# First version of a raw-semaphore DLRM tower: gathered embeddings, bilinear pair interactions in split float32r, and a three-layer MLP

A Trainium2 kernel in raw Bass, reviewed for correctness before it was run.

## The reference

~~~python
import numpy as np
import jax
import jax.numpy as jnp
def _softmax(x, axis=-1):
    return jax.nn.softmax(x, axis=axis)
def _gelu(x):
    return jax.nn.gelu(x, approximate=True)
def _silu(x):
    return jax.nn.silu(x)
def _sigmoid(x):
    return jax.nn.sigmoid(x)
def _layernorm(x, axis=-1, eps=1e-05):
    m = jnp.mean(x, axis=axis, keepdims=True)
    v = jnp.var(x, axis=axis, keepdims=True)
    return (x - m) / jnp.sqrt(v + eps)
def _scatter_add(tgt, idx, src, axis=0):
    return tgt.at[idx].add(src)
def _segment_sum(src, seg, n):
    return jax.ops.segment_sum(src, seg, n)
kernel_name = 'mk_dlrm_tower_d1_rec_r8_250044'
def setup_inputs(seed: int=0):
    np.random.seed(seed)
    _w = jnp.asarray
    def _rec_inputs():
        import jax
        import jax.numpy as jnp
        _tk = jax.random.key(seed)
        dense_ctx = jax.random.normal(jax.random.fold_in(_tk, 190), (2048, 16), jnp.float32)
        ids = jnp.stack([jax.random.randint(jax.random.fold_in(_tk, 200 + f), (2048,), 0, v, jnp.int32) for f, v in enumerate([1250, 1250, 12500, 12500, 1000, 1250, 1000, 125000, 125000, 1250, 12500, 1000, 125000, 1250, 125000, 12500, 125000, 1000, 1250, 12500, 1000, 1250, 1250, 1000, 1250, 1250, 12500, 1000, 125000, 12500, 12500, 1000, 1250, 1000, 1250, 1000, 12500, 1000, 1250, 12500])], axis=1)
        tbl_0 = 0.05 * jax.random.normal(jax.random.fold_in(_tk, 500 + 0), (1250, 32), jnp.float32)
        tbl_1 = 0.05 * jax.random.normal(jax.random.fold_in(_tk, 500 + 1), (1250, 32), jnp.float32)
        tbl_2 = 0.05 * jax.random.normal(jax.random.fold_in(_tk, 500 + 2), (12500, 32), jnp.float32)
        tbl_3 = 0.05 * jax.random.normal(jax.random.fold_in(_tk, 500 + 3), (12500, 32), jnp.float32)
        tbl_4 = 0.05 * jax.random.normal(jax.random.fold_in(_tk, 500 + 4), (1000, 32), jnp.float32)
        tbl_5 = 0.05 * jax.random.normal(jax.random.fold_in(_tk, 500 + 5), (1250, 32), jnp.float32)
        tbl_6 = 0.05 * jax.random.normal(jax.random.fold_in(_tk, 500 + 6), (1000, 32), jnp.float32)
        tbl_7 = 0.05 * jax.random.normal(jax.random.fold_in(_tk, 500 + 7), (125000, 32), jnp.float32)
        tbl_8 = 0.05 * jax.random.normal(jax.random.fold_in(_tk, 500 + 8), (125000, 32), jnp.float32)
        tbl_9 = 0.05 * jax.random.normal(jax.random.fold_in(_tk, 500 + 9), (1250, 32), jnp.float32)
        tbl_10 = 0.05 * jax.random.normal(jax.random.fold_in(_tk, 500 + 10), (12500, 32), jnp.float32)
        tbl_11 = 0.05 * jax.random.normal(jax.random.fold_in(_tk, 500 + 11), (1000, 32), jnp.float32)
        tbl_12 = 0.05 * jax.random.normal(jax.random.fold_in(_tk, 500 + 12), (125000, 32), jnp.float32)
        tbl_13 = 0.05 * jax.random.normal(jax.random.fold_in(_tk, 500 + 13), (1250, 32), jnp.float32)
        tbl_14 = 0.05 * jax.random.normal(jax.random.fold_in(_tk, 500 + 14), (125000, 32), jnp.float32)
        tbl_15 = 0.05 * jax.random.normal(jax.random.fold_in(_tk, 500 + 15), (12500, 32), jnp.float32)
        tbl_16 = 0.05 * jax.random.normal(jax.random.fold_in(_tk, 500 + 16), (125000, 32), jnp.float32)
        tbl_17 = 0.05 * jax.random.normal(jax.random.fold_in(_tk, 500 + 17), (1000, 32), jnp.float32)
        tbl_18 = 0.05 * jax.random.normal(jax.random.fold_in(_tk, 500 + 18), (1250, 32), jnp.float32)
        tbl_19 = 0.05 * jax.random.normal(jax.random.fold_in(_tk, 500 + 19), (12500, 32), jnp.float32)
        tbl_20 = 0.05 * jax.random.normal(jax.random.fold_in(_tk, 500 + 20), (1000, 32), jnp.float32)
        tbl_21 = 0.05 * jax.random.normal(jax.random.fold_in(_tk, 500 + 21), (1250, 32), jnp.float32)
        tbl_22 = 0.05 * jax.random.normal(jax.random.fold_in(_tk, 500 + 22), (1250, 32), jnp.float32)
        tbl_23 = 0.05 * jax.random.normal(jax.random.fold_in(_tk, 500 + 23), (1000, 32), jnp.float32)
        tbl_24 = 0.05 * jax.random.normal(jax.random.fold_in(_tk, 500 + 24), (1250, 32), jnp.float32)
        tbl_25 = 0.05 * jax.random.normal(jax.random.fold_in(_tk, 500 + 25), (1250, 32), jnp.float32)
        tbl_26 = 0.05 * jax.random.normal(jax.random.fold_in(_tk, 500 + 26), (12500, 32), jnp.float32)
        tbl_27 = 0.05 * jax.random.normal(jax.random.fold_in(_tk, 500 + 27), (1000, 32), jnp.float32)
        tbl_28 = 0.05 * jax.random.normal(jax.random.fold_in(_tk, 500 + 28), (125000, 32), jnp.float32)
        tbl_29 = 0.05 * jax.random.normal(jax.random.fold_in(_tk, 500 + 29), (12500, 32), jnp.float32)
        tbl_30 = 0.05 * jax.random.normal(jax.random.fold_in(_tk, 500 + 30), (12500, 32), jnp.float32)
        tbl_31 = 0.05 * jax.random.normal(jax.random.fold_in(_tk, 500 + 31), (1000, 32), jnp.float32)
        tbl_32 = 0.05 * jax.random.normal(jax.random.fold_in(_tk, 500 + 32), (1250, 32), jnp.float32)
        tbl_33 = 0.05 * jax.random.normal(jax.random.fold_in(_tk, 500 + 33), (1000, 32), jnp.float32)
        tbl_34 = 0.05 * jax.random.normal(jax.random.fold_in(_tk, 500 + 34), (1250, 32), jnp.float32)
        tbl_35 = 0.05 * jax.random.normal(jax.random.fold_in(_tk, 500 + 35), (1000, 32), jnp.float32)
        tbl_36 = 0.05 * jax.random.normal(jax.random.fold_in(_tk, 500 + 36), (12500, 32), jnp.float32)
        tbl_37 = 0.05 * jax.random.normal(jax.random.fold_in(_tk, 500 + 37), (1000, 32), jnp.float32)
        tbl_38 = 0.05 * jax.random.normal(jax.random.fold_in(_tk, 500 + 38), (1250, 32), jnp.float32)
        tbl_39 = 0.05 * jax.random.normal(jax.random.fold_in(_tk, 500 + 39), (12500, 32), jnp.float32)
        _rk = jax.random.fold_in(_tk, 7)
        W_top1 = 0.0354441 * jax.random.normal(jax.random.fold_in(_tk, 801), (796, 512), jnp.float32)
        W_top2 = 0.0441942 * jax.random.normal(jax.random.fold_in(_tk, 802), (512, 256), jnp.float32)
        W_top3 = 0.0625 * jax.random.normal(jax.random.fold_in(_tk, 803), (256, 1), jnp.float32)
        b_top1 = jnp.zeros((512,), jnp.float32)
        b_top2 = jnp.zeros((256,), jnp.float32)
        return (dense_ctx, ids, tbl_0, tbl_1, tbl_2, tbl_3, tbl_4, tbl_5, tbl_6, tbl_7, tbl_8, tbl_9, tbl_10, tbl_11, tbl_12, tbl_13, tbl_14, tbl_15, tbl_16, tbl_17, tbl_18, tbl_19, tbl_20, tbl_21, tbl_22, tbl_23, tbl_24, tbl_25, tbl_26, tbl_27, tbl_28, tbl_29, tbl_30, tbl_31, tbl_32, tbl_33, tbl_34, tbl_35, tbl_36, tbl_37, tbl_38, tbl_39, W_top1, b_top1, W_top2, b_top2, W_top3)
    dense_ctx, ids, tbl_0, tbl_1, tbl_2, tbl_3, tbl_4, tbl_5, tbl_6, tbl_7, tbl_8, tbl_9, tbl_10, tbl_11, tbl_12, tbl_13, tbl_14, tbl_15, tbl_16, tbl_17, tbl_18, tbl_19, tbl_20, tbl_21, tbl_22, tbl_23, tbl_24, tbl_25, tbl_26, tbl_27, tbl_28, tbl_29, tbl_30, tbl_31, tbl_32, tbl_33, tbl_34, tbl_35, tbl_36, tbl_37, tbl_38, tbl_39, W_top1, b_top1, W_top2, b_top2, W_top3 = _rec_inputs()
    def _L0_rec_setup():
        import jax, jax.numpy as jnp
        import numpy as np
        NUM_FIELDS = 40
        _I_IDX, _J_IDX = np.triu_indices(NUM_FIELDS, k=1)
        key = jax.random.key(seed)
        k1, k2 = jax.random.split(key)
        batch, num_fields, embed_dim = (1024, NUM_FIELDS, 32)
        num_interactions = num_fields * (num_fields - 1) // 2
        embeddings = jax.random.normal(k1, (batch, num_fields, embed_dim), dtype=jnp.float32)
        W = jax.random.normal(k2, (num_interactions, embed_dim, embed_dim), dtype=jnp.float32)
        return {'embeddings': embeddings, 'W': W}
    _L0_rec_all = _L0_rec_setup()
    _L0_rec_in = {k: v for k, v in _L0_rec_all.items() if k in ('W',)}
    del _L0_rec_all
    return {'dense_ctx': dense_ctx, 'ids': ids, 'tbl_0': tbl_0, 'tbl_1': tbl_1, 'tbl_2': tbl_2, 'tbl_3': tbl_3, 'tbl_4': tbl_4, 'tbl_5': tbl_5, 'tbl_6': tbl_6, 'tbl_7': tbl_7, 'tbl_8': tbl_8, 'tbl_9': tbl_9, 'tbl_10': tbl_10, 'tbl_11': tbl_11, 'tbl_12': tbl_12, 'tbl_13': tbl_13, 'tbl_14': tbl_14, 'tbl_15': tbl_15, 'tbl_16': tbl_16, 'tbl_17': tbl_17, 'tbl_18': tbl_18, 'tbl_19': tbl_19, 'tbl_20': tbl_20, 'tbl_21': tbl_21, 'tbl_22': tbl_22, 'tbl_23': tbl_23, 'tbl_24': tbl_24, 'tbl_25': tbl_25, 'tbl_26': tbl_26, 'tbl_27': tbl_27, 'tbl_28': tbl_28, 'tbl_29': tbl_29, 'tbl_30': tbl_30, 'tbl_31': tbl_31, 'tbl_32': tbl_32, 'tbl_33': tbl_33, 'tbl_34': tbl_34, 'tbl_35': tbl_35, 'tbl_36': tbl_36, 'tbl_37': tbl_37, 'tbl_38': tbl_38, 'tbl_39': tbl_39, 'W_top1': W_top1, 'b_top1': b_top1, 'W_top2': W_top2, 'b_top2': b_top2, 'W_top3': W_top3, 'L0_rec_W': _L0_rec_in['W']}
def reference(dense_ctx, ids, tbl_0, tbl_1, tbl_2, tbl_3, tbl_4, tbl_5, tbl_6, tbl_7, tbl_8, tbl_9, tbl_10, tbl_11, tbl_12, tbl_13, tbl_14, tbl_15, tbl_16, tbl_17, tbl_18, tbl_19, tbl_20, tbl_21, tbl_22, tbl_23, tbl_24, tbl_25, tbl_26, tbl_27, tbl_28, tbl_29, tbl_30, tbl_31, tbl_32, tbl_33, tbl_34, tbl_35, tbl_36, tbl_37, tbl_38, tbl_39, W_top1, b_top1, W_top2, b_top2, W_top3, L0_rec_W):
    import jax
    import jax.numpy as jnp
    def _L0_rec_ref(embeddings, W):
        import jax, jax.numpy as jnp
        import numpy as np
        NUM_FIELDS = 40
        _I_IDX, _J_IDX = np.triu_indices(NUM_FIELDS, k=1)
        vi = embeddings[:, _I_IDX, :]
        vj = embeddings[:, _J_IDX, :]
        return jnp.einsum('bke,kef,bkf->bk', vi, W, vj)
    e = jnp.stack([tbl_0[ids[:, 0]], tbl_1[ids[:, 1]], tbl_2[ids[:, 2]], tbl_3[ids[:, 3]], tbl_4[ids[:, 4]], tbl_5[ids[:, 5]], tbl_6[ids[:, 6]], tbl_7[ids[:, 7]], tbl_8[ids[:, 8]], tbl_9[ids[:, 9]], tbl_10[ids[:, 10]], tbl_11[ids[:, 11]], tbl_12[ids[:, 12]], tbl_13[ids[:, 13]], tbl_14[ids[:, 14]], tbl_15[ids[:, 15]], tbl_16[ids[:, 16]], tbl_17[ids[:, 17]], tbl_18[ids[:, 18]], tbl_19[ids[:, 19]], tbl_20[ids[:, 20]], tbl_21[ids[:, 21]], tbl_22[ids[:, 22]], tbl_23[ids[:, 23]], tbl_24[ids[:, 24]], tbl_25[ids[:, 25]], tbl_26[ids[:, 26]], tbl_27[ids[:, 27]], tbl_28[ids[:, 28]], tbl_29[ids[:, 29]], tbl_30[ids[:, 30]], tbl_31[ids[:, 31]], tbl_32[ids[:, 32]], tbl_33[ids[:, 33]], tbl_34[ids[:, 34]], tbl_35[ids[:, 35]], tbl_36[ids[:, 36]], tbl_37[ids[:, 37]], tbl_38[ids[:, 38]], tbl_39[ids[:, 39]]], axis=1)
    z = _L0_rec_ref(e, L0_rec_W)
    z = z.reshape(z.shape[0], -1)
    h = jnp.concatenate([z, dense_ctx], axis=1)
    h = jnp.maximum(h @ W_top1 + b_top1, 0.0)
    h = jnp.maximum(h @ W_top2 + b_top2, 0.0)
    y = h @ W_top3
    return y
_drawn_inputs = setup_inputs
def setup_inputs(seed=0):
    import zlib
    import numpy as np
    out = dict(_drawn_inputs(seed))
    spreads = {'b_top1': (0.0, 0.1), 'b_top2': (0.0, 0.1)}
    factors = {}
    for name, (base, spread) in spreads.items():
        noise = np.random.default_rng([zlib.crc32(name.encode()), seed]).standard_normal(out[name].shape)
        drawn = base * np.exp(spread * noise) if base else spread * noise
        out[name] = jnp.asarray(drawn.astype(out[name].dtype))
    for name, factor in factors.items():
        out[name] = (out[name] * factor).astype(out[name].dtype)
    return out
~~~

## The kernel

A first version; none has passed the check yet.

The kernel gathers 40 embedding fields for 512 rows at a time and computes all 780 bilinear interactions. Each weight and each embedding is split into a float32r high part and a float32r remainder, stacked over the 128 contraction rows, so one fast matmul gives a near-fp32 product. VectorE multiplies the result by the other embedding, a sliding block of ones sums over the embedding dimension into packed z rows, and z with the dense features feeds the MLP. ScalarE, VectorE and TensorE follow one static step list inside a four-trip loop, ordered by hand-placed counting semaphores, and staging and hidden activations share the memory of buffers that are idle at the time.

~~~python
from contextlib import ExitStack
import concourse.bass as bass
from concourse import mybir
F32 = mybir.dt.float32
F32R = mybir.dt.float32r
I32 = mybir.dt.int32
U32 = mybir.dt.uint32
ALU = mybir.AluOpType
ACT = mybir.ActivationFunctionType
P = 128
BATCH, FIELDS, E, DENSE = 2048, 40, 32, 16
H1, H2 = 512, 256
B = 512
GROUPS = BATCH // B
ROW_TILES = B // P
FPC = P // E
CHUNKS = FIELDS // FPC
def first_field(c, c_i):
    return 1 if c_i == c else 0
UNITS = [(c, jj, c_i) for c in range(CHUNKS) for c_i in range(c + 1) for jj in range(first_field(c, c_i), FPC)]
N_UNITS = len(UNITS)
PAIRS = []
for _c in range(CHUNKS):
    for _ci in range(_c + 1):
        _n = UNITS.index((_c, first_field(_c, _ci), _ci))
        _left = FPC - first_field(_c, _ci)
        while _left:
            PAIRS.append((_n, min(2, _left)))
            _n, _left = _n + PAIRS[-1][1], _left - PAIRS[-1][1]
N_PAIRS = len(PAIRS)
SLOTS = 3
PAIRS_UP = -(-N_PAIRS // SLOTS) * SLOTS
Z_UNITS = P // FPC
TILE_PAIRS = [[]]
for _p, (_n, _count) in enumerate(PAIRS):
    if sum(PAIRS[q][1] for q in TILE_PAIRS[-1]) + _count > Z_UNITS:
        TILE_PAIRS.append([])
    TILE_PAIRS[-1].append(_p)
Z_TILES = len(TILE_PAIRS)
Z_LAST = Z_TILES - 1
TILE_STARTS = [tile[0] for tile in TILE_PAIRS]
TILE_ENDS = [tile[-1] for tile in TILE_PAIRS]
def z_place(n):
    t = sum(PAIRS[p][0] <= n for p in TILE_STARTS) - 1
    quads = 3 if t == Z_LAST else 4
    pos, quad = divmod(n - PAIRS[TILE_STARTS[t]][0], quads)
    assert pos < E // FPC
    return t, quad, pos
GATHER_SLOTS = 5
TURN_IDS = GATHER_SLOTS * FPC * ROW_TILES
FILLS = FPC + 1
GROUP_FILLS = CHUNKS * FILLS + 1
W_COLS = N_UNITS * P
W_PIECES = 10
PIECE = W_COLS // W_PIECES
STAGES = 3
def group_steps():
    steps = [("split", 0)] + [("fill", 0, f) for f in range(FILLS)]
    pair, waiting = 0, []
    for c in range(CHUNKS):
        for c_i in range(c + 1):
            if c + 1 < CHUNKS and c_i == max(0, c - FILLS):
                steps.append(("split", c + 1))
            mine = [pair, pair + 1]
            pair += 2
            steps += [("multiply", p) for p in mine]
            steps += [("add", p) for p in waiting]
            waiting = mine
            if c + 1 < CHUNKS:
                steps += [("fill", c + 1, f) for f in range(FILLS) if c_i == max(0, c - FILLS + 1 + f)]
    steps += [("add", p) for p in waiting]
    return steps
STEPS = group_steps()
def dlrm_kernel(nc, tables, ids, dense_t, w_int, w1, b1, w2, b2, w3, out):
    with ExitStack() as ctx:
        def sb(name, shape, dt=F32):
            return ctx.enter_context(nc.sbuf_tensor(name, shape, dt))
        def psum(name, shape):
            return ctx.enter_context(nc.psum_tensor(name, shape, F32))
        def sem(name):
            return ctx.enter_context(nc.semaphore(name))
        w_parts = sb("w_parts", [P, W_COLS], F32R)
        ej_parts = sb("ej_parts", [P, 2, FPC, B], F32R)
        e_t = sb("e_t", [P, CHUNKS, B])
        prod = sb("prod", [P, SLOTS, 2, B])
        z_t = sb("z_t", [P, Z_TILES, B])
        w1_sb = sb("w1_sb", [P, Z_TILES, H1])
        w2_sb = sb("w2_sb", [P, H1 // P, H2])
        w3_sb = sb("w3_sb", [P, H2 // P])
        b1_sb = sb("b1_sb", [P, H1 // P])
        b2_sb = sb("b2_sb", [P, H2 // P])
        rows = sb("rows", [P, GATHER_SLOTS, ROW_TILES * FPC, E])
        parts = sb("parts", [P, ROW_TILES * FPC, 2, 2, E], F32R)
        ids_all = sb("ids_all", [P, GROUPS * ROW_TILES * FIELDS], I32)
        ids_now = sb("ids_now", [P, ROW_TILES * FIELDS], I32)
        eye = sb("eye", [P, P])
        eye_r = sb("eye_r", [P, P], F32R)
        ones = sb("ones", [P, 2 * E - FPC])
        y_sb = sb("y_sb", [P, GROUPS * ROW_TILES])
        prod_flat = prod[:].rearrange("p s u b -> p (s u b)")
        h1_sb = prod_flat[:, 0:H1 // P * B].rearrange("p (m b) -> p m b", b=B)
        h2_sb = prod_flat[:, H1 // P * B:(H1 + H2) // P * B].rearrange("p (m b) -> p m b", b=B)
        y_rows = prod_flat[0:GROUPS * ROW_TILES, 0:P]
        stages = [prod_flat[:, 0:PIECE], z_t[:].rearrange("p t b -> p (t b)")[:, 0:PIECE],
                  e_t[:].rearrange("p c b -> p (c b)")[:, 0:PIECE]]
        u_ps = psum("u_ps", [P, 2 * SLOTS, B])
        z_ps = psum("z_ps", [P, B])
        turn_ps = psum("turn_ps", [P, B])
        s_ids = sem("s_ids")
        s_ids_now = sem("s_ids_now")
        s_blank = sem("s_blank")
        s_const = sem("s_const")
        s_ones_blank = sem("s_ones_blank")
        s_ones = sem("s_ones")
        s_eye_r = sem("s_eye_r")
        s_stage = [sem(f"s_stage{i}") for i in range(STAGES)]
        s_w_high = sem("s_w_high")
        s_w_split = sem("s_w_split")
        s_mlp_w = sem("s_mlp_w")
        s_z_blank = sem("s_z_blank")
        s_dense = sem("s_dense")
        s_rows = [sem(f"s_rows{i}") for i in range(GATHER_SLOTS)]
        s_slot_open = sem("s_slot_open")
        s_high = sem("s_high")
        s_low = sem("s_low")
        s_filled = sem("s_filled")
        s_drained = sem("s_drained")
        s_u = sem("s_u")
        s_prod = sem("s_prod")
        s_added = sem("s_added")
        s_z_out = sem("s_z_out")
        s_h1 = sem("s_h1")
        s_h1_relu = sem("s_h1_relu")
        s_h2 = sem("s_h2")
        s_h2_relu = sem("s_h2_relu")
        s_y_turned = sem("s_y_turned")
        s_y_rows = sem("s_y_rows")
        s_out = sem("s_out")
        N_M1, N_M2 = H1 // P, H2 // P
        block = ctx.enter_context(nc.Block())
        @block.sync
        def _(sp):
            sp.dma_start(ids_all[:], ids).then_inc(s_ids, 16)
            for q in range(W_PIECES):
                if q >= STAGES:
                    sp.wait_ge(s_w_split, q - STAGES + 1)
                for r in range(P // E):
                    sp.dma_start(stages[q % STAGES][E * r:E * r + E, :],
                                 w_int[:, PIECE * q:PIECE * (q + 1)]).then_inc(s_stage[q % STAGES], 16)
            sp.dma_start(w1_sb[:], w1).then_inc(s_mlp_w, 16)
            sp.dma_start(w2_sb[:], w2).then_inc(s_mlp_w, 16)
            sp.dma_start(w3_sb[:], w3).then_inc(s_mlp_w, 16)
            sp.dma_start(b1_sb[:], b1).then_inc(s_mlp_w, 16)
            sp.dma_start(b2_sb[:], b2).then_inc(s_mlp_w, 16)
            sp.wait_ge(s_z_blank, 1)
            dense_rows = z_t[3 * E:3 * E + DENSE, Z_LAST, :]
            sp.dma_start(dense_rows, dense_t[:, 0:B]).then_inc(s_dense, 16)
            with sp.Fori(1, GROUPS) as g:
                sp.wait_ge(s_h1, g * N_M1)
                sp.dma_start(dense_rows, dense_t[:, bass.ds(g * B, B)]).then_inc(s_dense, 16)
            sp.wait_ge(s_y_rows, 1)
            sp.dma_start(out, y_rows).then_inc(s_out, 16)
            sp.wait_ge(s_out, 16)
        @block.gpsimd
        def _(pool):
            pool.memset(eye[:], 0.0).then_inc(s_blank, 1)
            pool.wait_ge(s_blank, 1)
            pool.affine_select(out=eye[:], in_=eye[:], compare_op=ALU.not_equal, fill=1.0, base=0,
                               pattern=[[-1, P]], channel_multiplier=1).then_inc(s_const, 1)
            pool.wait_ge(s_ids, 16)
            with pool.Fori(0, GROUPS) as g:
                for c in range(CHUNKS):
                    turn, slot = divmod(c, GATHER_SLOTS)
                    if slot == 0:
                        pool.tensor_copy(ids_now[:, turn * TURN_IDS:(turn + 1) * TURN_IDS],
                                         ids_all[:, bass.ds(g * (ROW_TILES * FIELDS) + turn * TURN_IDS, TURN_IDS)]
                                         ).then_inc(s_ids_now, 1)
                        pool.wait_ge(s_ids_now, g * (CHUNKS // GATHER_SLOTS) + (turn + 1))
                    if c >= GATHER_SLOTS:
                        pool.wait_ge(s_filled, g * GROUP_FILLS + (GROUP_FILLS + (c - GATHER_SLOTS + 1) * FILLS))
                    else:
                        pool.wait_ge(s_filled, g * GROUP_FILLS + (c + CHUNKS - GATHER_SLOTS + 1) * FILLS)
                    pool.sem_inc(s_slot_open, 1)
                    for f in range(FPC):
                        for t in range(ROW_TILES):
                            at = (FPC * c + f) * ROW_TILES + t
                            pool.indirect_dma_start(
                                out=rows[:, slot, t * FPC + f, :], out_offset=None, in_=tables[FPC * c + f],
                                in_offset=bass.IndirectOffsetOnAxis(ap=ids_now[:, at:at + 1].bitcast(U32), axis=0),
                            ).then_inc(s_rows[slot], 16)
        @block.scalar
        def _(act):
            act.sem_inc(s_drained, 1)
            act.sem_inc(s_z_out, 1)
            act.wait_ge(s_const, 1)
            act.copy(eye_r[:], eye[:]).then_inc(s_eye_r, 1)
            for q in range(W_PIECES):
                act.wait_ge(s_stage[q % STAGES], 16 * (P // E) * (q // STAGES + 1))
                act.copy(w_parts[:, PIECE * q:PIECE * (q + 1)], stages[q % STAGES]).then_inc(s_w_high, 1)
            act.wait_ge(s_mlp_w, 5 * 16)
            with act.Fori(0, GROUPS) as g:
                for step in STEPS:
                    if step[0] == "split":
                        _, c = step
                        turn, slot = divmod(c, GATHER_SLOTS)
                        act.wait_ge(s_rows[slot], g * (16 * ROW_TILES * FPC * (CHUNKS // GATHER_SLOTS))
                                    + 16 * ROW_TILES * FPC * (turn + 1))
                        twice = rows[:, slot].unsqueeze(2).to_broadcast([P, ROW_TILES * FPC, 2, E])
                        act.copy(parts[:, :, :, 0, :], twice).then_inc(s_high, 1)
                    if step[0] == "fill":
                        _, c, f = step
                        act.wait_ge(s_filled, g * GROUP_FILLS + (GROUP_FILLS + c * FILLS + f + 1))
                        dst = ej_parts[:, c % 2, f, :] if f < FPC else e_t[:, c, :]
                        act.copy(dst, turn_ps[:]).then_inc(s_drained, 1)
                    if step[0] == "add":
                        p = step[1]
                        if p in TILE_ENDS:
                            t = TILE_ENDS.index(p)
                            top = 3 * E if t == Z_LAST else P
                            act.wait_ge(s_added, g * PAIRS_UP + (SLOTS + p + 1))
                            act.copy(z_t[0:top, t, :], z_ps[0:top, :]).then_inc(s_z_out, 1)
                for m in range(N_M1):
                    act.wait_ge(s_h1, g * N_M1 + (m + 1))
                    act.activation(h1_sb[:, m, :], u_ps[:, m, :], ACT.Relu, bias=b1_sb[:, m:m + 1]
                                   ).then_inc(s_h1_relu, 1)
                for m in range(N_M2):
                    act.wait_ge(s_h2, g * N_M2 + (m + 1))
                    act.activation(h2_sb[:, m, :], u_ps[:, N_M1 + m, :], ACT.Relu, bias=b2_sb[:, m:m + 1]
                                   ).then_inc(s_h2_relu, 1)
                act.wait_ge(s_filled, g * GROUP_FILLS + 2 * GROUP_FILLS)
                act.copy(y_sb[:, bass.ds(g * ROW_TILES, ROW_TILES)], turn_ps[:, 0:ROW_TILES]).then_inc(s_drained, 1)
            act.wait_ge(s_y_turned, 1)
            act.copy(y_rows, turn_ps[0:GROUPS * ROW_TILES, 0:P]).then_inc(s_y_rows, 1)
        @block.vector
        def _(dve):
            dve.sem_inc(s_prod, SLOTS)
            dve.memset(ones[:], 0.0).then_inc(s_ones_blank, 1)
            dve.wait_ge(s_ones_blank, 1)
            for m in range(FPC):
                dve.memset(ones[E * m:E * m + E, E - FPC + m:E - FPC + m + 1], 1.0).then_inc(s_ones, 1)
            dve.memset(z_t[3 * E:P, Z_LAST, :], 0.0).then_inc(s_z_blank, 1)
            half = slice(P // 2, P)
            for q in range(W_PIECES):
                dve.wait_ge(s_w_high, q + 1)
                w_q = w_parts[half, PIECE * q:PIECE * (q + 1)]
                dve.tensor_tensor(w_q, stages[q % STAGES][half, :], w_q.bitcast(F32), ALU.subtract
                                  ).then_inc(s_w_split, 1)
            with dve.Fori(0, GROUPS) as g:
                for step in STEPS:
                    if step[0] == "split":
                        _, c = step
                        slot = c % GATHER_SLOTS
                        dve.wait_ge(s_high, g * CHUNKS + (c + 1))
                        twice = rows[:, slot].unsqueeze(2).to_broadcast([P, ROW_TILES * FPC, 2, E])
                        dve.tensor_tensor(parts[:, :, :, 1, :], twice, parts[:, :, :, 0, :].bitcast(F32),
                                          ALU.subtract).then_inc(s_low, 1)
                    if step[0] == "multiply":
                        p = step[1]
                        first, count = PAIRS[p]
                        c, jj, c_i = UNITS[first]
                        slot = p % SLOTS
                        dve.wait_ge(s_u, g * N_PAIRS + (p + 1))
                        dve.wait_ge(s_added, g * PAIRS_UP + (p + 1))
                        if c_i == c:
                            dve.wait_ge(s_drained, g * GROUP_FILLS + (1 + (c + 1) * FILLS))
                        e_i = e_t[:, c_i:c_i + 1, :].to_broadcast([P, count, B])
                        dve.tensor_tensor(prod[:, slot, 0:count, :], u_ps[:, 2 * slot:2 * slot + count, :], e_i,
                                          ALU.mult).then_inc(s_prod, 1 if p < N_PAIRS - 1 else 1 + PAIRS_UP - N_PAIRS)
        @block.tensor
        def _(pe):
            pe.sem_inc(s_added, SLOTS)
            pe.sem_inc(s_filled, GROUP_FILLS)
            four_parts = parts[:].rearrange("p n a b e -> p n (a b e)")
            whole_rows = rows[:].rearrange("p s (t f) e -> p s t (f e)", f=FPC)
            pe.wait_ge(s_eye_r, 1)
            pe.wait_ge(s_ones, FPC)
            pe.wait_ge(s_w_split, W_PIECES)
            pe.wait_ge(s_mlp_w, 5 * 16)
            with pe.Fori(0, GROUPS) as g:
                for step in STEPS:
                    if step[0] == "fill":
                        _, c, f = step
                        if f == 0:
                            pe.wait_ge(s_low, g * CHUNKS + (c + 1))
                        pe.wait_ge(s_drained, g * GROUP_FILLS + (c * FILLS + f + 1))
                        for t in range(ROW_TILES):
                            cols = turn_ps[:, t * P:(t + 1) * P]
                            if f < FPC:
                                mm = pe.matmul(cols, four_parts[:, t * FPC + f, :], eye_r[:], start=True, stop=True)
                            else:
                                mm = pe.transpose(cols, whole_rows[:, c % GATHER_SLOTS, t, :], eye[:])
                        mm.then_inc(s_filled, 1)
                    if step[0] == "multiply":
                        p = step[1]
                        first, count = PAIRS[p]
                        slot = p % SLOTS
                        pe.wait_ge(s_prod, g * PAIRS_UP + (p + 1))
                        for u in range(count):
                            c, jj, c_i = UNITS[first + u]
                            if c_i == 0:
                                pe.wait_ge(s_drained, g * GROUP_FILLS + (1 + c * FILLS + jj + 1))
                            w = w_parts[:, P * (first + u):P * (first + u + 1)]
                            mm = pe.matmul(u_ps[:, 2 * slot + u, :], w, ej_parts[:, c % 2, jj, :],
                                           start=True, stop=True)
                        mm.then_inc(s_u, 1)
                    if step[0] == "add":
                        p = step[1]
                        first, count = PAIRS[p]
                        slot = p % SLOTS
                        pe.wait_ge(s_prod, g * PAIRS_UP + (SLOTS + p + 1))
                        for u in range(count):
                            n = first + u
                            t, quad, pos = z_place(n)
                            if u == 0 and p in TILE_STARTS:
                                pe.wait_ge(s_z_out, g * Z_TILES + (t + 1))
                            last_of_quad = not any(z_place(k)[:2] == (t, quad) for k in range(n + 1, N_UNITS))
                            mm = pe.matmul(z_ps[E * quad:E * quad + E, :],
                                           ones[:, E - FPC - FPC * pos:2 * E - FPC - FPC * pos],
                                           prod[:, slot, u, :], start=(pos == 0), stop=last_of_quad)
                        mm.then_inc(s_added, 1 if p < N_PAIRS - 1 else 1 + PAIRS_UP - N_PAIRS)
                pe.wait_ge(s_prod, g * PAIRS_UP + (SLOTS + PAIRS_UP))
                for m in range(N_M1):
                    for t in range(Z_LAST):
                        pe.matmul(u_ps[:, m, :], w1_sb[:, t, m * P:(m + 1) * P], z_t[:, t, :],
                                  start=(t == 0), stop=False)
                pe.wait_ge(s_z_out, g * Z_TILES + (Z_TILES + 1))
                pe.wait_ge(s_dense, g * 16 + 16)
                for m in range(N_M1):
                    pe.matmul(u_ps[:, m, :], w1_sb[:, Z_LAST, m * P:(m + 1) * P], z_t[:, Z_LAST, :],
                              start=False, stop=True).then_inc(s_h1, 1)
                for k in range(N_M1):
                    pe.wait_ge(s_h1_relu, g * N_M1 + (k + 1))
                    for m in range(N_M2):
                        mm = pe.matmul(u_ps[:, N_M1 + m, :], w2_sb[:, k, m * P:(m + 1) * P], h1_sb[:, k, :],
                                       start=(k == 0), stop=(k == N_M1 - 1))
                        if k == N_M1 - 1:
                            mm.then_inc(s_h2, 1)
                pe.wait_ge(s_h2_relu, g * N_M2 + N_M2)
                pe.wait_ge(s_drained, g * GROUP_FILLS + GROUP_FILLS)
                for t in range(ROW_TILES):
                    for k in range(N_M2):
                        mm = pe.matmul(turn_ps[:, t:t + 1], h2_sb[:, k, t * P:(t + 1) * P], w3_sb[:, k:k + 1],
                                       start=(k == 0), stop=(k == N_M2 - 1))
                mm.then_inc(s_filled, 1)
            pe.wait_ge(s_drained, GROUPS * GROUP_FILLS + 1)
            pe.matmul(turn_ps[0:GROUPS * ROW_TILES, 0:P], y_sb[:], eye[:], start=True, stop=True
                      ).then_inc(s_y_turned, 1)
def pair_index(i, j):
    return i * FIELDS - i * (i + 1) // 2 + j - i - 1
def unit_pairs():
    none = FIELDS * (FIELDS - 1) // 2
    return [[pair_index(FPC * c_i + s, FPC * c + jj) if FPC * c_i + s < FPC * c + jj else none
             for s in range(FPC)] for c, jj, c_i in UNITS]
def z_row_sources():
    pairs = FIELDS * (FIELDS - 1) // 2
    none = pairs + DENSE
    source = [[none] * Z_TILES for _ in range(P)]
    for n, four in enumerate(unit_pairs()):
        t, quad, pos = z_place(n)
        for s, k in enumerate(four):
            source[E * quad + FPC * pos + s][t] = k if k < pairs else none
    for d in range(DENSE):
        source[3 * E + d][Z_LAST] = pairs + d
    return source
def kernel(**inputs):
    import numpy as np
    import concourse.bacc as bacc
    from concourse.bass_utils import run_bass_kernel_spmd
    x = {k: np.asarray(v) for k, v in inputs.items()}
    w = np.concatenate([x["L0_rec_W"], np.zeros((1, E, E), np.float32)])
    w = w[np.array(unit_pairs()).reshape(-1)].transpose(2, 0, 1).reshape(E, W_COLS)
    w1 = np.concatenate([x["W_top1"], np.zeros((1, H1), np.float32)])[np.array(z_row_sources())]
    arrays = {
        "ids": x["ids"].reshape(GROUPS, ROW_TILES, P, FIELDS).transpose(2, 0, 3, 1).reshape(P, -1),
        "dense_t": x["dense_ctx"].T,
        "w_int": w,
        "w1": w1,
        "b1": x["b_top1"].reshape(H1 // P, P).T,
        "w2": x["W_top2"].reshape(H1 // P, P, H2).transpose(1, 0, 2),
        "b2": x["b_top2"].reshape(H2 // P, P).T,
        "w3": x["W_top3"].reshape(H2 // P, P).T,
    }
    for f in range(FIELDS):
        arrays[f"tbl_{f}"] = x[f"tbl_{f}"]
    arrays = {k: np.ascontiguousarray(v) for k, v in arrays.items()}
    nc = bacc.Bacc("TRN2", target_bir_lowering=False, num_devices=1)
    ap = {k: nc.dram_tensor(k, a.shape, mybir.dt.from_np(a.dtype), kind="ExternalInput").ap()
          for k, a in arrays.items()}
    y = nc.dram_tensor("y", (GROUPS * ROW_TILES, P), F32, kind="ExternalOutput").ap()
    dlrm_kernel(nc, [ap[f"tbl_{f}"] for f in range(FIELDS)], ap["ids"], ap["dense_t"], ap["w_int"],
                ap["w1"], ap["b1"], ap["w2"], ap["b2"], ap["w3"], y)
    r = run_bass_kernel_spmd(nc, [arrays], core_ids=[0])
    return r.results[0]["y"].reshape(BATCH, 1)
~~~

## The check

The check is the build for the chip, then a run in the instruction-level simulator with its race detector on. The run must end, and the outputs must be finite and agree with the reference within bounds. The ways it can end:

A. it passes
B. a data race: two accesses to the same memory (SBUF, PSUM or DRAM) that nothing orders, a PSUM bank conflict among them
C. a semaphore race: a wait that different increments can meet, or an increment or clear that is not ordered with a wait and can change what the wait sees
D. deadlock or hang: instructions wait on each other for ever, whether the build finds the cycle, the simulator stops, or the run times out
E. NaN or inf turns up in an output or on the way
F. wrong values: finite, but they differ from the reference by more than the check allows
G. a read of memory that was never written or still holds another tile's data, or an access out of bounds
H. the build refuses the kernel: no space, an operand or instruction that the hardware rules do not allow, or a check of the builder such as low-precision accumulation
I. the chip stops the program with an error

## The review, before the run

**Constants.** There are 210 units and 110 pairs, so `PAIRS_UP` is 111. The z tiles hold 31, 32, 31, 31, 31, 31 and 23 units. The last tile has three quadrants and 23 units, so `pos` stays at 7 or below and the assert holds. `GROUP_FILLS` is 51.

**u_ps and prod.** PE multiply `p` waits for `s_prod` at `g*111+p+1`. With the initial 3, that means DVE finished `p-3`. DVE waits for `s_added` at the same value, which is add `p-3`. The last pair increments by 2, so each group starts at `3+111g`. Step order is m4 m5 a2 a3. DVE's multiply 5 needs a2, and PE reaches a2 needing only DVE's multiply 2, so no cycle forms.

**turn_ps.** PE fill waits for `g*51+c*5+f+1` drained, and ACT adds one per fill plus one for y. The initial 1 and the 51 per group match, including `GROUPS * GROUP_FILLS + 1` at the end.

**parts (single buffer).** ACT's split of `c+1` follows its drain of all five fills of `c`, so PE has finished reading. DVE follows through `s_high`, and PE's `s_low` wait covers DVE's reads.

**ej_parts and e_t.** Two chunk buffers alternate. PE completes in order, so the `s_filled` of a fill of chunk `c+1` covers the multiplies of chunk `c-1`. DVE waits for the `e_t` drain at `c_i == c`; later uses are covered.

**rows and ids_now.** For `c >= 5` the pool waits for chunk `c-5` of this group. For `c < 5` it waits at `g*51+(c+6)*5`, which is chunk `c+5` of the previous group. Each half of `ids_now` is rewritten only after the wait at c=9 or c=4 has proved its old gathers complete. Each gather semaphore gains 256 per turn, and the next turn starts after ACT's wait.

**z_ps and z_t.** `s_z_out` at `g*7+t+1` means tile `t-1` has been copied out. Each quadrant starts its own accumulation, and the Trainium skill's PSUM page says the written-bits clear per bank and 32-partition quadrant. The four open groups therefore do not disturb each other. Layer 1 reads tiles 0–5 after the tile-6 wait, and tile 6 after `Z_TILES + 1` and `s_dense`.

**Aliases.** The staging view of `z_t` ends at column 2688; tile 6 begins at 3072, so its memset survives. `h1_sb` and `h2_sb` are written after PE's last read of `prod`. DVE overwrites them only after `s_u` of the next group, which follows layers 2 and 3 on PE. `s_stage` receives 64 per piece, and reuse waits for `s_w_split`.

**Dense rows.** Each reload waits for `s_h1 >= 4g`, after the last matmul that reads them. ACT writes only partitions 0–95 there.

**Layout.** Partition order (a, b, e) of `parts` matches the four copies of w: high for partitions 0–63, remainder for 64–127. Column order (unit, s, e), `pair_index`, the shared `z_place` mapping and the zero row 796 agree with the reference. The ones slice puts block `m` at output row `4*pos+m`.

**Initialisation and numerics.** `z_t` rows 112–127 of tile 6 are zeroed, and a one-unit pair reads only its own half. Float32r high plus remainder keeps roughly fp32 accuracy if writes round to float32r. Every float32r operand is produced in that dtype.

**Space.** PSUM uses 6+1+1 banks, exactly 8. SBUF comes to about 212,432 bytes per partition, or 212,512 with small tensors rounded to 32. The skill's SBUF page leaves about 208 KiB, 212,992 bytes. Some 480 bytes remain for anything the builder reserves.

**Least trusted.** The SBUF fit is the narrowest margin. Next are the fp32 matmuls into partitions 96–127 and the three-free-dimension subtract; both look legal.

A 64%, B 6%, C 3%, D 5%, E 1%, F 6%, G 2%, H 12%, I 1%

Forecast: A

## The result

The version passed the check.

## Why

The version passed, and it is the only run shown, so the ordering below comes from counting in the code. Each slip described is not run.

**Padding of the pair counters.** There are 110 pairs in three slots, and `PAIRS_UP` is 111. `s_prod` starts at 3. Each group's last multiply adds `1 + PAIRS_UP - N_PAIRS`, which is 2, so group 0 ends at 3 + 109 + 2 = 114. PE's `pe.wait_ge(s_prod, g * PAIRS_UP + (SLOTS + PAIRS_UP))` asks for exactly 114. With a plain increment of 1 the count stops at 113. PE would wait there, ScalarE would wait for an `s_h1` that only PE can give, and VectorE's first split of group 1 would wait for ScalarE's `s_high`. `s_added` carries the same padding.

**Aliased memory.** `h1_sb` and `h2_sb` fill all 3072 columns of `prod`. ScalarE writes them only after `s_h1` or `s_h2`, which follow PE's last add. VectorE writes `prod` in the next group only after `s_u`, which PE raises after it has read the hidden rows. Matmuls start and complete in program order, as the Trainium skill's page "TensorE: Matmul & The Clock Gate" states, so a later PE increment covers earlier PE reads.

**Gather slots.** For `c < GATHER_SLOTS` the pool waits for `g * GROUP_FILLS + (c + CHUNKS - GATHER_SLOTS + 1) * FILLS`. The initial 51 makes this the five fills of chunk `c + 5` in the previous group. The last of those fills is the transpose that reads `rows`. Without the `+ 1`, a gather could overwrite a slot that ScalarE, VectorE or PE is still reading.

The pool's waits on `s_filled` protect `ids_now` too. The wait at `c = 9` shows that chunk 4 has been filled, so the first half's gathers have ended before the next group rewrites that half.

**One bank for z.** Up to four quadrant accumulations are open in `z_ps` together. Each has `start=(pos == 0)` and its own 32 partitions, so one start does not clear another's written-bits. The `ones` window is always 32 columns wide, so a quadrant with only seven units still has all its rows written.

In the last tile `quads = 3` keeps partitions 96–127 free for dense features and zeros. With four quadrants there, those sums would not be copied, because `top = 3 * E`. The dense entries of `z_row_sources` would also replace some of their weight rows.

**The turn bank.** `s_drained` starts at 1 and gains 51 per group: 50 fills and one y copy. Before the y matmuls PE waits for `g * GROUP_FILLS + GROUP_FILLS`, when every fill has been drained. The four y columns share this bank, but the `k` loop is inside the `t` loop. Each column's sum is therefore complete before the next start clears the bits. With the two loops exchanged, the `k = 1` matmuls of the earlier columns would overwrite their sums.

**Layer 2.** Its two sums are interleaved with `k` outside, which is safe because `u_ps[:, N_M1 + m, :]` gives each its own bank.

**Layout and numerics.** The parts stand as high, low, high, low along the contraction. The weights are high in partitions 0–63 and remainder in 64–127. All four products therefore occur once. The same `z_place` drives both PE's output rows and the reordering of `W_top1`.

**Not settled.** The pass does not give the size of the numerical error. It does not show whether the two-part split is needed, or what the unread `s_slot_open` increment is for. How many bytes of SBUF the builder left free is not shown either.

## On a chip

The pass leaves open whether the chip treats float32r, in the ScalarE copies, the VectorE subtracts and the matmuls, as the simulator does; the two-part split depends on that, and nothing shown settles it. It also leaves open the speed of the kernel, which nothing shown measures.

## The review in hindsight

The forecast of A was right. The deciding step was following each counter across a group boundary: "The last pair increments by 2, so each group starts at `3+111g`", and the match of 51 drains per group with the final `GROUPS * GROUP_FILLS + 1`. The check that `ids_now` is rewritten only after its gathers have ended closed a place that is easy to skip.

The review has gaps in coverage. It ordered layer 3 but did not examine its four y column sums, which share the bank of `turn_ps`. It also passed over layer 2's two interleaved sums, and the final turn of `y_sb` into 16 output rows. The loop order `for t` outside `for k`, and the separate banks `N_M1 + m`, would have closed the first two in a line each. The third is closed by row index `g * ROW_TILES + t`, which matches `reshape(BATCH, 1)`.

The SBUF sum of 212,432 bytes was a useful check. It left H at 12%, naming the SBUF fit, with the builder's own reserve unknown, as least trusted and two operand forms next, which is fair from the code alone.

## What to carry to other kernels

When hand-placed semaphores count across loop trips, add up every increment of one trip, padding included, and compare the sum with the stride in the waits; then compare the initial credits with the constant part of each wait. Do this for every engine that waits on the counter. Where several matmul sums, each with its own start, share a PSUM bank, check that they use separate 32-partition quadrants or that each sum ends before the next one starts. For every alias of a buffer, name the increment that shows the last reader of the old contents has finished.
